# A change to a kernel

A Trainium2 kernel in raw Bass. Each change is traced through the code before it is run; then its result is given, and at the end why.

## The inputs

From the reference program:

~~~python
kernel_name = 'mk_adj_resnorm_d2_adj_256_4e2169'
~~~

The reference program's inputs, by name, type and shape:

~~~text
x: float32 [8, 2048, 256]
adj: int32 [8, 2048, 2048]
L0_gnn_W: float32 [512, 256]
L0_gnn_b: float32 [256]
L1_gnn_W: float32 [4, 256, 64]
L1_gnn_a_src: float32 [4, 5, 64]
L1_gnn_a_dst: float32 [4, 5, 64]
L1_gnn_bias: float32 [4, 64]
L1_gnn_ln_gamma: float32 [4, 64]
L1_gnn_ln_beta: float32 [4, 64]
~~~

## The kernel

This version passes the check below. Parts that the changes do not touch are left out, as marked.

~~~python
from contextlib import ExitStack
import concourse.bass as bass
from concourse import mybir
ALU = mybir.AluOpType
ACT = mybir.ActivationFunctionType
AX = mybir.AxisListType
F32 = mybir.dt.float32
F16 = mybir.dt.float16
BF16 = mybir.dt.bfloat16
I32 = mybir.dt.int32
U32 = mybir.dt.uint32
U8 = mybir.dt.uint8
P = 128
B, N, C = 8, 2048, 256
HEADS, HO = 4, 64
HW = HO + 1
S = 25
JT = N // P
TILES = B * JT
QT = 4
IB = QT * P
QUADS = TILES // QT
BQ = JT // QT
RING = 6
WORD = 16
WORDS = N // WORD
WPT = P // WORD
NIB = 4
TOP = 32
CH = 5
# ... lines 31 to 46 stand in the diff
        return here[0]
    def wait(self, sem, count):
        if count(self.last) <= 0:
# ... lines 50 to 67 stand in the diff
    return quad.q + (u + ahead) // QT, (u + ahead) % QT
class Chain:
    def __init__(self, eng, sem):
        self.eng, self.sem, self.n = eng, sem, 0
    def then(self, instruction):
        self.n += 1
        instruction.then_inc(self.sem, 1)
        self.eng.wait_ge(self.sem, self.n)
# ... lines 76 to 86 stand in the diff
            return ctx.enter_context(nc.sbuf_tensor(name, shape, dt))
        def ps(name, shape, dt):
            return ctx.enter_context(nc.psum_tensor(name, shape, dt))
        def sem(name):
            return ctx.enter_context(nc.semaphore(name))
        id16 = sb("id16", [P, P], F16)
        id32 = sb("id32", [P, P], F32)
        pack = sb("pack", [P, WPT], BF16)
        wordkey = sb("wordkey", [P, WORDS], F32)
# ... lines 96 to 102 stand in the diff
        wcat = sb("wcat", [P, 2, C + 2 * HEADS], F32)
        bias_b = sb("bias_b", [P, C], F32)
        gamma_b = sb("gamma_b", [P, C], F32)
        beta_b = sb("beta_b", [P, C], F32)
        eps0 = sb("eps0", [P, 1], F32)
        eps1 = sb("eps1", [P, 1], F32)
        rowbase = sb("rowbase", [P, TILES], F32)
        adj_sb = sb("adj_sb", [P, N], I32)
        mask_sb = sb("mask_sb", [P, N], F16)
        stage = sb("stage", [P, JT, P], BF16)
        maskT = sb("maskT", [P, RING * JT, IB], U8)
        key_a = sb("key_a", [P, WORDS], F32)
        key_b = sb("key_b", [P, WORDS], F32)
        top = sb("top", [P, TOP], F32)
        topi = sb("topi", [P, TOP], I32)
        part = sb("part", [P, TOP, NIB], I32)
        high = sb("high", [P, TOP], I32)
        value = sb("value", [P, TOP, NIB], F32)
        pad = sb("pad", [P, S], F32)
        lim = [sb(f"lim{p}", [P, 2], F32) for p in range(2)]
        idx = [sb(f"idx{p}", [P, S], U32) for p in range(2)]
        rows = sb("rows", [P, CH, CR * C], F32)
        cmax = sb("cmax", [P, CH, C], F32)
        agg = sb("agg", [P, C], F32)
        xt = [sb(f"xt{p}", [P, C], F32) for p in range(2)]
        xaT = sb("xaT", [P, 4, P], F32)
        r0 = sb("r0", [P, C], F32)
        st0 = sb("st0", [P, 6], F32)
# ... lines 131 to 169 stand in the diff
        s_x = [sem(f"s_xin{p}") for p in range(2)]
        s_mask = sem("s_mask")
# ... lines 172 to 175 left out
        s_keyread = sem("s_keyread")
        s_topk = sem("s_topk")
        s_idx = sem("s_idx")
        s_rows = [sem(f"s_rows{c}") for c in range(CH)]
        s_rfree = sem("s_rfree")
# ... lines 181 to 185 left out
        s_r0 = sem("s_r0")
        s_late = sem("s_late")
# ... lines 188 to 217 stand in the diff
                  (gamma_b[:], gamma.rearrange("h e -> (h e)").partition_broadcast(P)),
                  (beta_b[:], beta.rearrange("h e -> (h e)").partition_broadcast(P)),
                  (rowbase[:], c_base),
                  (dst[:, 0, :].rearrange("p (h e) -> p h e", h=HEADS), a_src[:, 0, :].partition_broadcast(P)),
                  (dst[:, 1, :].rearrange("p (h e) -> p h e", h=HEADS), a_dst[:, 0, :].partition_broadcast(P)),
                  (wcat[:, 0, 0:C].rearrange("p (h e) -> p h e", h=HEADS), w1.rearrange("h (c p) e -> p c h e", p=P)[:, 0]),
                  (wcat[:, 1, 0:C].rearrange("p (h e) -> p h e", h=HEADS), w1.rearrange("h (c p) e -> p c h e", p=P)[:, 1])]
# ... lines 225 to 227 left out
        def _(sp):
            for dst_ap, src in consts:
                sp.dma_start(dst_ap, src).then_inc(s_const, 16)
            sp.dma_start(adj_sb[:], adj_rows[0:P, :]).then_inc(s_adj, 16)
# ... lines 232 to 256 stand in the diff
                if not quad.on(u, 0):
                    return
# ... lines 259 to 266 stand in the diff
                            rows[:, c, r * C:(r + 1) * C], None, x_rows,
                            bass.IndirectOffsetOnAxis(ap=idx[p][:, k:k + 1], axis=0)).then_inc(s_rows[c], 16)
            run_quads(pool, step)
        @block.scalar
        def _(act):
            act.wait_ge(s_const, CONST)
            act.wait_ge(s_setup, 1)
            def transposed(quad, u, g_of):
                qg, ug = after(quad, u, g_of)
                for hf in range(2):
                    quad.wait(s_T, lambda q: 2 * (QT * q + u + g_of) + hf + 1)
                    quad.wait(s_key, lambda q: QT * q + u + g_of)
                    src = pT[hf][:, :].rearrange("p (j i) -> p j i", i=P)
                    nc.scalar.activation(stage[:, hf * HALF:(hf + 1) * HALF, :], src, ACT.Copy).then_inc(s_stage, 1)
# ... lines 281 to 348 stand in the diff
            dve.wait_ge(s_const, CONST)
            for c in range(2):
                for k in range(2):
                    nc.vector.tensor_tensor(r0[:], wcat[:, c, 0:C], dst[:, k, :], ALU.mult).then_inc(s_wa, 1)
                    dve.wait_ge(s_wa, 4 * c + 2 * k + 1)
                    nc.vector.tensor_reduce(wcat[:, c, C + HEADS * k:C + HEADS * (k + 1)],
                                            r0[:].rearrange("p (h e) -> p h e", h=HEADS), axis=AX.X, op=ALU.add).then_inc(s_wa, 1)
                    dve.wait_ge(s_wa, 4 * c + 2 * k + 2)
            nc.vector.memset(r0[:, 0:1], 0.0).then_inc(s_blk, RING)
            nc.vector.memset(r0[:, 1:2], 0.0).then_inc(s_setup, 1)
            def top32(ch):
                a, b = key_a, key_b
                for k in range(0, TOP, 8):
                    ch.then(nc.vector.max(top[:, k:k + 8], a[:]))
# ... lines 363 to 392 stand in the diff
                                                bitmask[:].unsqueeze(1).to_broadcast([P, TOP, NIB]), ALU.bitwise_and))
                ch.then(nc.vector.tensor_tensor(value[:], high[:].unsqueeze(2).to_broadcast([P, TOP, NIB]),
                                                colkey[:].unsqueeze(1).to_broadcast([P, TOP, NIB]), ALU.add))
                ch.then(nc.vector.scalar_tensor_tensor(a3, part[:], 0.0, value[:], ALU.is_gt, ALU.mult))
                top32(ch)
                nc.vector.tensor_scalar(lim[p][:, 0:1], top[:, S:S + 1], 0.0, -BIG, ALU.is_gt, ALU.mult)
                nc.vector.tensor_scalar(lim[p][:, 1:2], top[:, 0:1], 0.0, BIG, ALU.is_gt, ALU.mult)
# ... lines 400 to 433 stand in the diff
                nc.vector.tensor_reduce(cmax[:, c, :], rows[:, c, :].rearrange("p (r f) -> p f r", f=C),
                                        axis=AX.X, op=ALU.max).then_inc(s_rfree, 1)
            def aggregate(quad, u):
                quad.wait(s_rfree, lambda q: CH * (QT * q + u + 2))
                quad.wait(s_xaT, lambda q: QT * q + u)
                ch = Chain(dve, s_maxc)
# ... lines 440 to 514 stand in the diff
            pe.wait_ge(s_const, CONST)
            pe.wait_ge(s_setup, 1)
            def transpose_mask(quad, u, g_of):
                quad.wait(s_mask, lambda q: QT * q + u + g_of + 1)
                for hf in range(2):
                    quad.wait(s_ring, lambda q: 2 * (QT * q + u + g_of - 1) + hf + 1)
                    for j in range(HALF):
                        jt = hf * HALF + j
                        last = nc.tensor.transpose(pT[hf][:, j * P:(j + 1) * P], mask_sb[:, jt * P:(jt + 1) * P], id16[:])
# ... lines 524 to 551 stand in the diff
                last.then_inc(s_xaT, 1)
                quad.wait(s_xaE, lambda q: QT * q + u)
                for c in range(4):
                    nc.tensor.matmul(p_lin, xaT[:, c, :], w0_sb[:, c, :], start=(c == 0), stop=False)
                nc.tensor.matmul(p_lin, ones_row[:], b0_sb[:], start=False, stop=True).then_inc(s_lin, 1)
            def product1(quad, u):
# ... lines 558 to 564 stand in the diff
                    nc.tensor.matmul(p_h, x1T[:, c, :], wcat[:, c, :], start=(c == 0), stop=(c == 1))
# ... lines 566 to 600 stand in the diff
    import numpy as np
# ... lines 602 to 610 stand in the diff
        "id32": (np.eye(P, dtype=np.float32), F32),
        "pack": (pack, BF16),
        "wordkey": (rows((WORDS - 1 - np.arange(WORDS)) * 2.0 ** WORD, np.float32), F32),
# ... lines 614 to 620 stand in the diff
        'L1_gnn_ln_gamma', 'L1_gnn_ln_beta']
_OUTS = [((B, N, C), 'float32')]
def kernel(**inputs):
# ... lines 624 to 630 left out
    for name in _INS:
        a = _np.ascontiguousarray(inputs[name])
        arrays[f"in_{name}_dram"] = a
        args.append(nc.dram_tensor(f"in_{name}_dram", a.shape, _mybir.dt.from_np(a.dtype), kind="ExternalInput").ap())
    for name, (a, dt) in constants().items():
# ... lines 636 to 638 left out
        args.append(nc.dram_tensor(f"const_{name}_dram", a.shape, dt, kind="ExternalInput").ap())
    for i, (shape, dtype) in enumerate(_OUTS):
        dt = _mybir.dt.from_np(_np.dtype(dtype))
        args.append(nc.dram_tensor(f"out_{i}_dram", shape, dt, kind="ExternalOutput").ap())
# ... lines 643 to 645 left out
~~~

## The check

Each version is built for the chip and then run in the instruction-level simulator with its race detector on. The run must end, and the outputs must be finite and agree with the reference within bounds. A version can fail by a data race, a semaphore race, a deadlock, NaN or inf, wrong values, a read of memory that it has not written, or a refusal by the build. The simulator fills memory that was never written with NaN and refuses most reads of bytes that still belong to an earlier tile.

## Change 1, to the kernel above

~~~diff
--- before.py
+++ after.py
@@ -31,16 +31,16 @@
 CR = S // CH
 HALF = JT // 2
 UNITS = JT * 2
+US = UNITS // QT
 UVB = 4
 BIG = 3.0e38
 FIN = QT * (BQ + 1)
-CHUNK_AFTER = [0, 2, 4, 5, 7]
 LN0_EPS = 1e-5
 HEAD_EPS = 1e-6
 LEAK = 0.01
 class Quad:
     def __init__(self, eng, q, first, last):
-        self.eng, self.q, self.first, self.last = eng, q, first, last
+        self.eng, self.q, self.first, self.last, self.par = eng, q, first, last, first // BQ % 2
     def on(self, u, lag):
         here = [0 <= QT * q + u - lag < TILES for q in (self.first, self.last)]
         assert here[0] == here[1]
@@ -50,18 +50,35 @@
             return
         assert count(self.first) > 0
         self.eng.wait_ge(sem, count(self.q))
+    def wait_alone(self, sem, count, go):
+        self.wait(sem, count)
+        if count(self.last) > 0:
+            self.eng.sem_inc(go, 1)
 def run_quads(eng, step):
     def quad(q, first, last):
         for u in range(QT):
             step(Quad(eng, q, first, last), u)
-    for a, b in ((0, 1), (1, BQ), (BQ, BQ + 1), (BQ + 1, BQ + 2), (BQ + 2, QUADS - 1), (QUADS - 1, QUADS),
-                 (QUADS, QUADS + 1), (QUADS + 1, QUADS + BQ), (QUADS + BQ, QUADS + BQ + 1),
-                 (QUADS + BQ + 1, QUADS + BQ + 2)):
-        if b == a + 1:
-            quad(a, a, a)
-        else:
-            with eng.Fori(a, b) as q:
-                quad(q, a, b - 1)
+    def loop(a, b):
+        with eng.Fori(a, b) as q:
+            quad(q, a, b - 1)
+    quad(0, 0, 0)
+    loop(1, BQ - 1)
+    quad(BQ - 1, BQ - 1, BQ - 1)
+    quad(BQ, BQ, BQ)
+    quad(BQ + 1, BQ + 1, BQ + 1)
+    loop(BQ + 2, 2 * BQ)
+    with eng.Fori(1, B // 2 - 1) as pair:
+        for par in range(2):
+            with eng.Fori(0, BQ) as k:
+                quad(pair * (2 * BQ) + (k + par * BQ), (2 + par) * BQ, (B - 4 + par + 1) * BQ - 1)
+    loop(QUADS - 2 * BQ, QUADS - BQ)
+    loop(QUADS - BQ, QUADS - 1)
+    quad(QUADS - 1, QUADS - 1, QUADS - 1)
+    quad(QUADS, QUADS, QUADS)
+    loop(QUADS + 1, QUADS + BQ - 1)
+    quad(QUADS + BQ - 1, QUADS + BQ - 1, QUADS + BQ - 1)
+    quad(QUADS + BQ, QUADS + BQ, QUADS + BQ)
+    quad(QUADS + BQ + 1, QUADS + BQ + 1, QUADS + BQ + 1)
 def projected(quad, u):
     return QT * quad.q + u - 1 if QT * quad.first + u <= TILES + 1 else TILES
 def after(quad, u, ahead):
@@ -76,11 +93,14 @@
     def end(self):
         self.eng.sem_clear(self.sem)
 def layers_program(nc, x, adj, w0, b0, w1, a_src, a_dst, bias1, gamma, beta,
-                   c_id16, c_id32, c_pack, c_wordkey, c_nib, c_mask, c_col, c_sel, c_base, out):
+                   c_id16, c_id32, c_pack, c_wordkey, c_nib, c_mask, c_col, c_base, out):
     x_rows = x.rearrange("b n c -> (b n) c")
     adj_rows = adj.rearrange("b n m -> (b n) m")
     out_rows = out.rearrange("b n c -> (b n) c")
-    x1_dram = nc.dram_tensor("x1_dram", (B * N, C), F32).ap()
+    xh_dram = nc.dram_tensor("xh_dram", (B * N, 2 * C), F32).ap()
+    r_dram = nc.dram_tensor("r_dram", (HEADS, B * N), F32).ap()
+    xh_blocks = xh_dram.rearrange("(m i p) c -> p (m i) c", i=QT, p=P)
+    out_blocks = out_rows.rearrange("(m i p) c -> p (m i) c", i=QT, p=P)
     ctx = ExitStack()
     with ctx:
         def sb(name, shape, dt):
@@ -96,7 +116,6 @@
         nibkey = sb("nibkey", [P, NIB], F32)
         bitmask = sb("bitmask", [P, NIB], I32)
         colkey = sb("colkey", [P, NIB], F32)
-        sel = sb("sel", [HEADS, HEADS, P], F32)
         w0_sb = sb("w0_sb", [P, 4, C], F32)
         b0_sb = sb("b0_sb", [1, C], F32)
         ones_row = sb("ones_row", [1, P], F32)
@@ -131,39 +150,37 @@
         mv0 = sb("mv0", [P, 2], F32)
         sd0 = sb("sd0", [P, 1], F32)
         rs0 = sb("rs0", [P, 1], F32)
-        x1 = [sb(f"x1_{p}", [P, C], F32) for p in range(2)]
+        xh = [sb(f"xh{p}", [P, 2, C], F32) for p in range(2)]
         x1T = sb("x1T", [P, 2, P], F32)
         hs = sb("hs", [P, 2 * JT, HEADS, HW], F32)
-        esT = sb("esT", [HEADS, RING * IB], F32)
-        bj = sb("bj", [P, 2 * JT, HEADS], F32)
-        dj = sb("dj", [P, 2 * JT, HEADS], F32)
-        ndj = sb("ndj", [P, 2 * JT, HEADS], F32)
-        rb = sb("rb", [P, HEADS, IB], F32)
+        qj = sb("qj", [P, 2 * JT, HEADS], F32)
+        dj = sb("dj", [P, HEADS], F32)
+        er = [sb(f"er{p}", [HEADS, P], F32) for p in range(2)]
+        rb = sb("rb", [P, 2, HEADS, IB], F32)
         uv = [sb(f"uv{k}", [P, 2, IB], F32) for k in range(UVB)]
+        sT = sb("sT", [HW, HEADS, IB], F32)
         rden = sb("rden", [P, QT, HEADS], F32)
         dst = sb("dst", [P, QT, C], F32)
-        x1r = [sb(f"x1r{p}", [P, C], F32) for p in range(2)]
-        oh = sb("oh", [P, C], F32)
-        sth = sb("sth", [P, HEADS, 6], F32)
-        mvh = sb("mvh", [P, HEADS, 2], F32)
-        sdh = sb("sdh", [P, HEADS], F32)
-        rsh = sb("rsh", [P, HEADS], F32)
-        stf = sb("stf", [P, 6], F32)
-        mvf = sb("mvf", [P, 2], F32)
+        xr = sb("xr", [P, QT, C], F32)
+        sth = sb("sth", [P, QT * HEADS, 6], F32)
+        mvh = sb("mvh", [P, QT * HEADS, 2], F32)
+        sdh = sb("sdh", [P, QT * HEADS], F32)
+        rsh = sb("rsh", [P, QT * HEADS], F32)
+        stf = sb("stf", [P, QT, 6], F32)
+        mvf = sb("mvf", [P, QT, 2], F32)
+        sdf = sb("sdf", [P, QT], F32)
+        rsf = sb("rsf", [P, QT], F32)
         r1 = sb("r1", [P, 1], F32)
-        sdf = sb("sdf", [P, 1], F32)
-        rsf = sb("rsf", [P, 1], F32)
-        outb = [sb(f"outb{p}", [P, C], F32) for p in range(2)]
         acc = [ps(f"acc{i}", [P, 512], F32) for i in range(QT)]
         pT = [ps(f"pT{i}", [P, HALF * P], F16) for i in range(2)]
         pA = ps("pA", [P, 512], F32)
         pB = ps("pB", [P, 512], F32)
         p_lin, p_key = pB[:, 0:C], pB[:, 384:384 + WORDS]
         p_h = pB[:, 0:C + 2 * HEADS]
+        p_ed = pB[:, C + HEADS:C + 2 * HEADS]
         p_x1T, p_es = pA[:, 0:2 * P], pA[0:HEADS, 2 * P:3 * P]
         s_const = sem("s_const")
-        s_go_pool = sem("s_go_pool")
-        s_go_pe = sem("s_go_pe")
+        s_go = {e: sem(f"s_go_{e}") for e in ("sp", "act", "pool")}
         s_setup = sem("s_setup")
         s_wa = sem("s_wa")
         s_adj = sem("s_adj")
@@ -188,30 +205,34 @@
         s_mv0 = sem("s_mv0")
         s_sd0 = sem("s_sd0")
         s_x1 = sem("s_x1")
-        s_x1st = [sem(f"s_x1store{p}") for p in range(2)]
+        s_xhst = [sem(f"s_xhst{p}") for p in range(2)]
+        s_rst = [sem(f"s_rst{p}") for p in range(2)]
         s_x1T = sem("s_x1T")
         s_x1E = sem("s_x1E")
         s_h = sem("s_h")
         s_proj = sem("s_proj")
         s_ed = sem("s_ed")
-        s_es = sem("s_es")
         s_rb = sem("s_rb")
         s_v = sem("s_v")
         s_u = sem("s_u")
         s_pe = sem("s_pe")
         s_blk = sem("s_blk")
+        s_sT = sem("s_sT")
+        s_back = sem("s_back")
         s_accfree = sem("s_accfree")
         s_norm = sem("s_norm")
-        s_x1r = [sem(f"s_x1load{p}") for p in range(2)]
+        s_hload = sem("s_hload")
+        s_hused = sem("s_hused")
+        s_x1load = sem("s_x1load")
         s_fin = sem("s_fin")
         s_mvh = sem("s_mvh")
         s_sdh = sem("s_sdh")
         s_mvf = sem("s_mvf")
         s_sdf = sem("s_sdf")
         s_out = sem("s_out")
-        s_st = [sem(f"s_st{p}") for p in range(2)]
+        s_st = sem("s_st")
         consts = [(id16[:], c_id16), (id32[:], c_id32), (pack[:], c_pack), (wordkey[:], c_wordkey),
-                  (nibkey[:], c_nib), (bitmask[:], c_mask), (colkey[:], c_col), (sel[:], c_sel),
+                  (nibkey[:], c_nib), (bitmask[:], c_mask), (colkey[:], c_col),
                   (w0_sb[:], w0.rearrange("(c p) o -> p c o", p=P)),
                   (b0_sb[:], b0.rearrange("(a n) -> a n", a=1)),
                   (bias_b[:], bias1.rearrange("h e -> (h e)").partition_broadcast(P)),
@@ -232,25 +253,40 @@
             def step(quad, u):
                 s, p = QT * quad.q + u, u % 2
                 if quad.on(u, -1):
-                    quad.wait(s_mask, lambda q: QT * q + u + 1)
+                    quad.wait_alone(s_mask, lambda q: QT * q + u + 1, s_go["sp"])
                     sp.dma_start(adj_sb[:], adj_rows[bass.ds((s + 1) * P, P), :]).then_inc(s_adj, 16)
                 if quad.on(u, 0):
-                    quad.wait(s_r0, lambda q: QT * q + u - 1)
+                    quad.wait_alone(s_r0, lambda q: QT * q + u - 1, s_go["sp"])
                     sp.dma_start(xt[p][:], x_rows[bass.ds(s * P, P), :]).then_inc(s_x[p], 16)
                 if quad.on(u, 2):
-                    quad.wait(s_x1, lambda q: QT * q + u - 1)
-                    sp.dma_start(x1_dram[bass.ds((s - 2) * P, P), :], x1[p][:]).then_inc(s_x1st[p], 16)
-                if quad.on(u, FIN):
-                    quad.wait(s_out, lambda q: QT * q + u - FIN - 1)
-                    quad.wait(s_x1st[p], lambda q: 16 * (2 * q + (u - FIN) // 2 + 1))
-                    sp.dma_start(x1r[p][:], x1_dram[bass.ds((s - FIN) * P, P), :]).then_inc(s_x1r[p], 16)
-                if quad.on(u, FIN + 1):
-                    quad.wait(s_out, lambda q: QT * q + u - FIN)
-                    sp.dma_start(out_rows[bass.ds((s - FIN - 1) * P, P), :], outb[1 - p][:]).then_inc(s_st[1 - p], 16)
+                    quad.wait_alone(s_proj, lambda q: QT * q + u - 1, s_go["sp"])
+                    sp.dma_start(xh_dram[bass.ds((s - 2) * P, P), :], xh[p][:].rearrange("p a c -> p (a c)")).then_inc(s_xhst[p], 16)
+                    sp.dma_start(r_dram[:, bass.ds((s - 2) * P, P)], er[p][:]).then_inc(s_rst[p], 16)
+                if u == QT - 1 and quad.on(u, QT * BQ - QT):
+                    m = quad.q - BQ + 1
+                    for o in range(2):
+                        quad.wait_alone(s_rst[o], lambda q: 32 * (q - BQ + 2), s_go["sp"])
+                    quad.wait_alone(s_v, lambda q: UNITS * (q - BQ), s_go["sp"])
+                    dst_rb = rb[:, bass.ds(m % 2, 1), :, :].rearrange("p a h i -> p (a h) i")
+                    src_rb = r_dram[:, bass.ds(m * IB, IB)].partition_broadcast(P)
+                    sp.dma_start(dst_rb, src_rb).then_inc(s_rb, 16)
+                fin = quad.on(u, FIN)
+                if u == 0 and quad.on(u, FIN + QT):
+                    quad.wait_alone(s_out, lambda q: q - BQ - 1, s_go["sp"])
+                    sp.dma_start(out_blocks[:, bass.ds((quad.q - BQ - 2) * QT, QT), :], xr[:]).then_inc(s_st, 16)
+                if fin and u == 0:
+                    quad.wait_alone(s_st, lambda q: 16 * (q - BQ - 1), s_go["sp"])
+                    for o in range(2):
+                        quad.wait_alone(s_xhst[o], lambda q: 32 * (q - BQ), s_go["sp"])
+                    sp.dma_start(xr[:], xh_blocks[:, bass.ds((quad.q - BQ - 1) * QT, QT), C:2 * C]).then_inc(s_hload, 16)
+                if fin and u == 2:
+                    quad.wait_alone(s_hused, lambda q: q - BQ, s_go["sp"])
+                    sp.dma_start(xr[:], xh_blocks[:, bass.ds((quad.q - BQ - 1) * QT, QT), 0:C]).then_inc(s_x1load, 16)
             run_quads(sp, step)
+            sp.wait_ge(s_st, 16 * QUADS)
             for p in range(2):
-                sp.wait_ge(s_st[p], 16 * TILES // 2)
-                sp.wait_ge(s_x1st[p], 16 * TILES // 2)
+                sp.wait_ge(s_xhst[p], 16 * TILES // 2)
+                sp.wait_ge(s_rst[p], 16 * TILES // 2)
         @block.gpsimd
         def _(pool):
             def step(quad, u):
@@ -259,8 +295,7 @@
                 p = u % 2
                 quad.wait(s_idx, lambda q: QT * q + u + 1)
                 for c in range(CH):
-                    quad.wait(s_rfree, lambda q: CH * (QT * q + u) + c + 1)
-                    pool.sem_inc(s_go_pool, 1)
+                    quad.wait_alone(s_rfree, lambda q: CH * (QT * q + u) + c + 1, s_go["pool"])
                     for r in range(CR):
                         k = c * CR + r
                         nc.gpsimd.indirect_dma_start(
@@ -281,68 +316,74 @@
                     quad.wait(s_blk, lambda q: q + (u + g_of) // QT + 1)
                     nc.scalar.activation(maskT[:, bass.ds(qg % RING * JT + hf * HALF, HALF), ug * P:(ug + 1) * P],
                                          src, ACT.Copy).then_inc(s_ring, 1)
-            def relu_units(quad, u, part):
-                par = (quad.q - BQ) // BQ % 2 * JT
-                for n in range(part * 4, part * 4 + 4):
-                    jt, hh, k = QT * u + n // 2, n % 2, n % UVB
-                    quad.wait(s_pe, lambda q: UNITS * (q - BQ) + 8 * u + n - UVB + 1)
-                    for i in range(2):
-                        h = 2 * hh + i
-                        last = nc.scalar.activation(uv[k][:, i, :], rb[:, h, :], ACT.Relu,
-                                                    bias=ndj[:, bass.ds(par + jt, 1), h], scale=bj[:, bass.ds(par + jt, 1), h])
-                    last.then_inc(s_v, 1)
+            def scaled(quad, u, n):
+                jt, hh, k = QT * u + n // 2, n % 2, n % UVB
+                quad.wait_alone(s_pe, lambda q: UNITS * (q - BQ) + US * u + n - UVB + 1, s_go["act"])
+                for i in range(2):
+                    h = 2 * hh + i
+                    last = nc.scalar.activation(uv[k][:, i, :], rb[:, bass.ds(quad.q % 2, 1), h, :].rearrange("p a i -> p (a i)"),
+                                                ACT.Copy, scale=qj[:, (1 - quad.par) * JT + jt, h:h + 1])
+                last.then_inc(s_v, 1)
+            def scaled_units(quad, u, a, b):
+                if quad.on(u, QT * BQ):
+                    for n in range(a, b):
+                        scaled(quad, u, n)
             def step(quad, u):
-                s, p = QT * quad.q + u, u % 2
-                if quad.on(u, -1):
-                    transposed(quad, u, 1)
-                att = quad.on(u, QT * BQ)
-                if att and u == 0:
-                    for h in range(HEADS):
-                        quad.wait(s_es, lambda q: HEADS * (q - BQ) + h + 1)
-                        nc.scalar.activation(rb[:, h, :], pA[:, :], ACT.Exp, scale=1.0 - LEAK).then_inc(s_rb, 1)
-                    act.wait_ge(s_rb, HEADS * (quad.q - BQ + 1))
+                if quad.on(u, QT * BQ):
+                    act.wait_ge(s_proj, projected(quad, u))
+                    if u == 0:
+                        quad.wait(s_rb, lambda q: 16 * (q - BQ + 1))
                 if quad.on(u, 1):
                     quad.wait(s_xaT, lambda q: QT * q + u)
                     quad.wait(s_lin, lambda q: QT * q + u - 1)
                     nc.scalar.activation(xaT[:, :, :], pA[:, :].rearrange("p (c i) -> p c i", c=4), ACT.Copy).then_inc(s_xaE, 1)
-                if att:
-                    act.wait_ge(s_proj, projected(quad, u))
-                    relu_units(quad, u, 0)
+                if u == 0 and quad.on(u, FIN):
+                    quad.wait(s_pe, lambda q: UNITS * (q - BQ))
+                    quad.wait(s_back, lambda q: q - BQ - 1)
+                    for h in range(HEADS):
+                        last = nc.scalar.activation(sT[:, h, :], acc[h][0:HW, :], ACT.Copy)
+                    last.then_inc(s_sT, 1)
+                scaled_units(quad, u, 0, 1)
+                if quad.on(u, -1):
+                    transposed(quad, u, 1)
+                scaled_units(quad, u, 1, 3)
                 if quad.on(u, 1):
                     quad.wait(s_mv0, lambda q: QT * q + u)
                     nc.scalar.activation(sd0[:], mv0[:, 1:2], ACT.Sqrt, bias=eps0[:]).then_inc(s_sd0, 1)
-                if att:
-                    relu_units(quad, u, 1)
+                if u == 2 and quad.on(u, FIN):
+                    quad.wait(s_mvh, lambda q: q - BQ)
+                    nc.scalar.activation(sdh[:], mvh[:, :, 1], ACT.Sqrt, bias=eps1[:]).then_inc(s_sdh, 1)
+                scaled_units(quad, u, 3, 5)
                 if quad.on(u, 1):
                     project(quad, u)
-                if quad.on(u, FIN):
-                    quad.wait(s_mvh, lambda q: QT * q + u - FIN + 1)
-                    nc.scalar.activation(sdh[:, :], mvh[:, :, 1], ACT.Sqrt, bias=eps1[:]).then_inc(s_sdh, 1)
-                    quad.wait(s_mvf, lambda q: QT * q + u - FIN + 1)
-                    nc.scalar.activation(sdf[:], mvf[:, 1:2], ACT.Sqrt, bias=eps0[:]).then_inc(s_sdf, 1)
+                scaled_units(quad, u, 5, 8)
+                if u == 3 and quad.on(u, FIN):
+                    quad.wait(s_mvf, lambda q: q - BQ)
+                    nc.scalar.activation(sdf[:], mvf[:, :, 1], ACT.Sqrt, bias=eps0[:]).then_inc(s_sdf, 1)
             def project(quad, u):
+                p = (u - 1) % 2
                 qg, ug = after(quad, u, -1)
                 quad.wait(s_x1T, lambda q: QT * q + u)
                 nc.scalar.activation(x1T[:, :, :], p_x1T.rearrange("p (c i) -> p c i", c=2), ACT.Copy).then_inc(s_x1E, 1)
                 quad.wait(s_h, lambda q: QT * q + u)
                 quad.wait(s_pe, lambda q: UNITS * (q + (u - 1) // QT - BQ))
+                quad.wait(s_rst[p], lambda q: 16 * (2 * q + (u - 1) // 2))
                 t = qg // BQ % 2 * JT + qg % BQ * QT + ug
-                hcopy = nc.scalar.activation(hs[:, bass.ds(t, 1), :, 0:HO],
-                                             pB[:, 0:C].rearrange("p (t h e) -> p t h e", t=1, h=HEADS), ACT.Copy)
-                hcopy.then_inc(s_ed, 1)
-                nc.scalar.activation(esT[:, bass.ds(qg % RING * IB + ug * P, P)], p_es, ACT.Copy).then_inc(s_ed, 1)
-                ed = pB[:, C + HEADS:C + 2 * HEADS]
-                nc.scalar.activation(bj[:, bass.ds(t, 1), :], ed.unsqueeze(1), ACT.Exp).then_inc(s_ed, 1)
-                nc.scalar.activation(dj[:, bass.ds(t, 1), :], ed.unsqueeze(1), ACT.Exp, scale=LEAK).then_inc(s_ed, 1)
-                quad.wait(s_ed, lambda q: 4 * (QT * q + u))
-                nc.scalar.activation(ndj[:, bass.ds(t, 1), :], dj[:, bass.ds(t, 1), :], ACT.Copy, scale=-1.0).then_inc(s_proj, 1)
+                nc.scalar.activation(dj[:], p_ed, ACT.Exp, scale=LEAK).then_inc(s_ed, 1)
+                nc.scalar.activation(qj[:, bass.ds(t, 1), :], p_ed.unsqueeze(1), ACT.Exp, scale=1.0 - LEAK)
+                nc.scalar.activation(er[p][:], p_es, ACT.Exp, scale=1.0 - LEAK)
+                nc.scalar.activation(xh[p][:, 1, :], pB[:, 0:C], ACT.Copy)
+                quad.wait(s_ed, lambda q: QT * q + u)
+                nc.scalar.activation(hs[:, bass.ds(t, 1), :, HO], dj[:].unsqueeze(1), ACT.Copy)
+                for h in range(HEADS):
+                    last = nc.scalar.activation(hs[:, bass.ds(t, 1), h, 0:HO], pB[:, h * HO:(h + 1) * HO].unsqueeze(1), ACT.Copy,
+                                                scale=dj[:, h:h + 1])
+                last.then_inc(s_proj, 1)
             quad0 = Quad(act, 0, 0, 0)
             transposed(quad0, 0, 0)
             run_quads(act, step)
         @block.vector
         def _(dve):
-            for t in range(2 * JT):
-                nc.vector.memset(hs[:, t, :, HO:HW], 1.0)
             nc.vector.memset(ones_row[:], 1.0)
             nc.vector.memset(eps0[:], LN0_EPS)
             nc.vector.memset(eps1[:], HEAD_EPS).then_inc(s_rfree, CH)
@@ -363,30 +404,32 @@
                     if k + 8 < TOP:
                         ch.then(nc.vector.match_replace(b[:], top[:, k:k + 8], a[:], 0.0))
                         a, b = b, a
-            def early(quad, u, g_of):
-                p = (u + g_of) % 2
-                g = QT * quad.q + u + g_of
+            def mask(quad, u, g_of):
                 quad.wait(s_adj, lambda q: 16 * (QT * q + u + g_of + 1))
                 quad.wait(s_T, lambda q: 2 * (QT * q + u + g_of))
                 nc.vector.tensor_scalar(mask_sb[:], adj_sb[:], 0.0, None, ALU.not_equal).then_inc(s_mask, 1)
+            a3, b3 = (k[:].rearrange("p (t n) -> p t n", n=NIB) for k in (key_a, key_b))
+            def search_words(quad, u, g_of, ch):
                 quad.wait(s_key, lambda q: QT * q + u + g_of + 1)
-                ch = Chain(dve, s_topk)
                 ch.then(nc.vector.scalar_tensor_tensor(key_b[:], p_key, 0.0, wordkey[:], ALU.is_gt, ALU.mult))
                 ch.then(nc.vector.tensor_tensor(key_a[:], p_key, key_b[:], ALU.add))
                 nc.vector.memset(pad[:, 0:1], 0.0).then_inc(s_keyread, 1)
                 top32(ch)
+            def search_nibbles(ch):
                 ch.then(nc.vector.tensor_copy(topi[:], top[:]))
                 nc.vector.tensor_scalar(high[:], topi[:], 10, (WORDS - 1) << 6, ALU.logical_shift_right, ALU.bitwise_and)
                 for n in range(NIB):
                     last = nc.vector.tensor_scalar(part[:, :, n], topi[:], WORD - NIB * (n + 1), 15,
                                                    ALU.logical_shift_right, ALU.bitwise_and)
                 ch.then(last)
-                a3, b3 = (k[:].rearrange("p (t n) -> p t n", n=NIB) for k in (key_a, key_b))
                 ch.then(nc.vector.tensor_tensor(value[:], high[:].unsqueeze(2).to_broadcast([P, TOP, NIB]),
                                                 nibkey[:].unsqueeze(1).to_broadcast([P, TOP, NIB]), ALU.add))
                 ch.then(nc.vector.scalar_tensor_tensor(b3, part[:], 0.0, value[:], ALU.is_gt, ALU.mult))
                 ch.then(nc.vector.tensor_tensor(a3, part[:], b3, ALU.add))
                 top32(ch)
+            def search_columns(quad, u, g_of, ch):
+                p = (u + g_of) % 2
+                g = QT * quad.q + u + g_of
                 ch.then(nc.vector.tensor_copy(topi[:], top[:]))
                 nc.vector.tensor_scalar(high[:], topi[:], 2, N - NIB, ALU.logical_shift_right, ALU.bitwise_and)
                 ch.then(nc.vector.tensor_tensor(part[:], topi[:].unsqueeze(2).to_broadcast([P, TOP, NIB]),
@@ -400,34 +443,30 @@
                 ch.then(nc.vector.tensor_scalar(pad[:], top[:, 0:S], 0.0, top[:, 0:1], ALU.is_equal, ALU.mult))
                 ch.then(nc.vector.tensor_tensor(pad[:], pad[:], top[:, 0:S], ALU.add))
                 ch.then(nc.vector.tensor_scalar(pad[:], pad[:], 1.0, -1.0, ALU.max, ALU.mult))
-                ch.then(nc.vector.tensor_scalar(idx[p][:], pad[:], rowbase[:, bass.ds(g, 1)], None, ALU.add))
-                nc.vector.memset(pad[:, 0:1], 0.0).then_inc(s_idx, 1)
+                nc.vector.tensor_scalar(idx[p][:], pad[:], rowbase[:, bass.ds(g, 1)], None, ALU.add).then_inc(s_idx, 1)
                 ch.end()
-            def late(quad, u):
+            def residual(quad, u, ch):
                 p = (u - 1) % 2
                 quad.wait(s_lin, lambda q: QT * q + u)
                 nc.vector.scalar_tensor_tensor(r0[:], p_lin, 0.0, xt[p][:], ALU.max, ALU.add).then_inc(s_r0, 1)
                 quad.wait(s_r0, lambda q: QT * q + u)
-                ch = Chain(dve, s_late)
                 ch.then(nc.vector.bn_stats(st0[:], r0[:]))
                 ch.then(nc.vector.bn_aggr(mv0[:], st0[:]))
                 nc.vector.memset(r1[:], 0.0).then_inc(s_mv0, 1)
+            def norm0(quad, u, ch):
+                p = (u - 1) % 2
                 quad.wait(s_sd0, lambda q: QT * q + u)
                 ch.then(nc.vector.reciprocal(rs0[:], sd0[:]))
                 ch.end()
-                quad.wait(s_x1st[p], lambda q: 16 * (2 * q + (u - 1) // 2))
+                quad.wait(s_xhst[p], lambda q: 16 * (2 * q + (u - 1) // 2))
                 quad.wait(s_x1T, lambda q: QT * q + u - 2)
-                nc.vector.tensor_scalar(x1[p][:], r0[:], mv0[:, 0:1], rs0[:], ALU.subtract, ALU.mult).then_inc(s_x1, 1)
+                nc.vector.tensor_scalar(xh[p][:, 0, :], r0[:], mv0[:, 0:1], rs0[:], ALU.subtract, ALU.mult).then_inc(s_x1, 1)
             def masked(quad, u, n):
-                par = (quad.q - BQ) // BQ % 2 * JT
-                jt, hh, k = QT * u + n // 2, n % 2, n % UVB
-                quad.wait(s_v, lambda q: UNITS * (q - BQ) + 8 * u + n + 1)
-                m = maskT[:, bass.ds((quad.q - BQ) % RING * JT + jt, 1), :].rearrange("p a i -> p (a i)")
-                for i in range(2):
-                    last = nc.vector.scalar_tensor_tensor(uv[k][:, i, :], uv[k][:, i, :],
-                                                          dj[:, bass.ds(par + jt, 1), 2 * hh + i], m, ALU.add, ALU.mult)
-                last.then_inc(s_u, 1)
-                if u == QT - 1 and n == 7:
+                jt, k = QT * u + n // 2, n % UVB
+                quad.wait(s_v, lambda q: UNITS * (q - BQ) + US * u + n + 1)
+                m = maskT[:, bass.ds((quad.q - BQ) % RING * JT + jt, 1), :].to_broadcast([P, 2, IB])
+                nc.vector.scalar_tensor_tensor(uv[k][:], uv[k][:], 1.0, m, ALU.max, ALU.mult).then_inc(s_u, 1)
+                if u == QT - 1 and n == US - 1:
                     nc.vector.memset(r1[:], 0.0).then_inc(s_blk, 1)
             def maximum(quad, u, c):
                 quad.wait(s_rows[c], lambda q: 16 * CR * (QT * q + u + 1))
@@ -440,75 +479,115 @@
                 ch.then(nc.vector.tensor_reduce(agg[:], cmax[:].rearrange("p c f -> p f c"), axis=AX.X, op=ALU.max))
                 nc.vector.tensor_scalar(agg[:], agg[:], lim[u % 2][:, 0:1], lim[u % 2][:, 1:2], ALU.max, ALU.min).then_inc(s_agg, 1)
                 ch.end()
-            def norm(quad):
-                quad.wait(s_pe, lambda q: UNITS * (q - BQ))
+            def divide(quad):
+                quad.wait(s_back, lambda q: q - BQ)
+                quad.wait(s_out, lambda q: q - BQ - 1)
                 ch = Chain(dve, s_norm)
+                sums = [a[:, 0:HEADS * HW].rearrange("p (h e) -> p h e", h=HEADS) for a in acc]
                 for i in range(QT):
-                    sums = acc[i][:, 0:HEADS * HW].rearrange("p (h e) -> p h e", h=HEADS)
-                    last = nc.vector.reciprocal(rden[:, i, :], sums[:, :, HO])
+                    last = nc.vector.reciprocal(rden[:, i, :], sums[i][:, :, HO])
                 ch.then(last)
                 for i in range(QT):
-                    sums = acc[i][:, 0:HEADS * HW].rearrange("p (h e) -> p h e", h=HEADS)
-                    last = nc.vector.tensor_tensor(dst[:, i, :].rearrange("p (h e) -> p h e", h=HEADS), sums[:, :, 0:HO],
+                    last = nc.vector.tensor_tensor(dst[:, i, :].rearrange("p (h e) -> p h e", h=HEADS), sums[i][:, :, 0:HO],
                                                    rden[:, i, :].unsqueeze(2).to_broadcast([P, HEADS, HO]), ALU.mult)
                 ch.then(last)
                 ch.end()
                 nc.vector.memset(r1[:], 0.0).then_inc(s_accfree, 1)
+            heads = dst[:].rearrange("p i (h e) -> p (i h) e", h=HEADS)
+            def per_head(a):
+                return a.unsqueeze(2).to_broadcast([P, QT * HEADS, HO])
+            def per_column(a):
+                return a[:].unsqueeze(1).to_broadcast([P, QT, C])
             def finish(quad, u):
-                p = u % 2
-                m = quad.q - BQ - 1
-                t = m // BQ % 2 * JT + m % BQ * QT + u
                 ch = Chain(dve, s_fin)
-                quad.wait(s_out, lambda q: QT * q + u - FIN)
-                oh3 = oh[:].rearrange("p (h e) -> p h e", h=HEADS)
-                def per_head(a):
-                    return a.unsqueeze(2).to_broadcast([P, HEADS, HO])
-                ch.then(nc.vector.tensor_tensor(oh[:], dst[:, u, :], bias_b[:], ALU.add))
-                ch.then(nc.vector.scalar_tensor_tensor(oh3, oh3, 0.0, hs[:, bass.ds(t, 1), :, 0:HO].rearrange("p a h e -> p (a h) e"),
-                                                       ALU.max, ALU.add))
-                for h in range(HEADS):
-                    last = nc.vector.bn_stats(sth[:, h, :], oh3[:, h, :])
-                ch.then(last)
-                for h in range(HEADS):
-                    last = nc.vector.bn_aggr(mvh[:, h, :], sth[:, h, :])
-                ch.then(last)
-                nc.vector.memset(r1[:], 0.0).then_inc(s_mvh, 1)
-                ch.then(nc.vector.tensor_tensor(oh3, oh3, per_head(mvh[:, :, 0]), ALU.subtract))
-                quad.wait(s_sdh, lambda q: QT * q + u - FIN + 1)
-                ch.then(nc.vector.reciprocal(rsh[:], sdh[:]))
-                ch.then(nc.vector.tensor_tensor(oh3, oh3, per_head(rsh[:]), ALU.mult))
-                ch.then(nc.vector.tensor_tensor(oh[:], oh[:], gamma_b[:], ALU.mult))
-                ch.then(nc.vector.tensor_tensor(oh[:], oh[:], beta_b[:], ALU.add))
-                quad.wait(s_x1r[p], lambda q: 16 * (2 * q + (u - FIN) // 2 + 1))
-                ch.then(nc.vector.tensor_tensor(oh[:], oh[:], x1r[p][:], ALU.add))
-                ch.then(nc.vector.bn_stats(stf[:], oh[:]))
-                ch.then(nc.vector.bn_aggr(mvf[:], stf[:]))
-                nc.vector.memset(r1[:], 0.0).then_inc(s_mvf, 1)
-                quad.wait(s_sdf, lambda q: QT * q + u - FIN + 1)
+                if u == 1:
+                    ch.then(nc.vector.tensor_tensor(dst[:], dst[:], per_column(bias_b), ALU.add))
+                    quad.wait(s_hload, lambda q: 16 * (q - BQ))
+                    ch.then(nc.vector.scalar_tensor_tensor(dst[:], dst[:], 0.0, xr[:], ALU.max, ALU.add))
+                    nc.vector.memset(r1[:], 0.0).then_inc(s_hused, 1)
+                    for h in range(QT * HEADS):
+                        last = nc.vector.bn_stats(sth[:, h, :], heads[:, h, :])
+                    ch.then(last)
+                    for h in range(QT * HEADS):
+                        last = nc.vector.bn_aggr(mvh[:, h, :], sth[:, h, :])
+                    ch.then(last)
+                    nc.vector.memset(r1[:], 0.0).then_inc(s_mvh, 1)
+                if u == 2:
+                    ch.then(nc.vector.tensor_tensor(heads, heads, per_head(mvh[:, :, 0]), ALU.subtract))
+                    quad.wait(s_sdh, lambda q: q - BQ)
+                    ch.then(nc.vector.reciprocal(rsh[:], sdh[:]))
+                    ch.then(nc.vector.tensor_tensor(heads, heads, per_head(rsh[:]), ALU.mult))
+                    ch.then(nc.vector.tensor_tensor(dst[:], dst[:], per_column(gamma_b), ALU.mult))
+                    ch.then(nc.vector.tensor_tensor(dst[:], dst[:], per_column(beta_b), ALU.add))
+                if u == 3:
+                    quad.wait(s_x1load, lambda q: 16 * (q - BQ))
+                    ch.then(nc.vector.tensor_tensor(dst[:], dst[:], xr[:], ALU.add))
+                    for i in range(QT):
+                        last = nc.vector.bn_stats(stf[:, i, :], dst[:, i, :])
+                    ch.then(last)
+                    for i in range(QT):
+                        last = nc.vector.bn_aggr(mvf[:, i, :], stf[:, i, :])
+                    ch.then(last)
+                    nc.vector.memset(r1[:], 0.0).then_inc(s_mvf, 1)
+                if u > 0:
+                    ch.end()
+            def finish_rows(quad):
+                ch = Chain(dve, s_fin)
+                quad.wait(s_sdf, lambda q: q - BQ)
                 ch.then(nc.vector.reciprocal(rsf[:], sdf[:]))
-                quad.wait(s_st[p], lambda q: 16 * (2 * q + (u - FIN) // 2))
-                nc.vector.tensor_scalar(outb[p][:], oh[:], mvf[:, 0:1], rsf[:], ALU.subtract, ALU.mult).then_inc(s_out, 1)
+                for i in range(QT):
+                    last = nc.vector.tensor_scalar(xr[:, i, :], dst[:, i, :], mvf[:, i, 0:1], rsf[:, i:i + 1], ALU.subtract, ALU.mult)
+                last.then_inc(s_out, 1)
                 ch.end()
             def step(quad, u):
-                if u == 0 and quad.on(u, FIN):
-                    norm(quad)
-                if quad.on(u, -1):
-                    early(quad, u, 1)
-                if quad.on(u, 1):
-                    late(quad, u)
-                att, gather = quad.on(u, QT * BQ), quad.on(u, 0)
-                if att:
-                    dve.wait_ge(s_proj, projected(quad, u))
-                for n in range(8):
+                ahead, behind, att, gather, fin = (quad.on(u, lag) for lag in (-1, 1, QT * BQ, 0, FIN))
+                search, later = Chain(dve, s_topk), Chain(dve, s_late)
+                def units(*ns):
                     if att:
-                        masked(quad, u, n)
-                    if gather and n in CHUNK_AFTER:
-                        maximum(quad, u, CHUNK_AFTER.index(n))
+                        for n in ns:
+                            masked(quad, u, n)
+                def maxima(*cs):
+                    if gather:
+                        for c in cs:
+                            maximum(quad, u, c)
+                if ahead:
+                    mask(quad, u, 1)
+                units(0)
+                if behind:
+                    residual(quad, u, later)
+                if fin and u == 0:
+                    divide(quad)
+                units(1)
+                if ahead:
+                    search_words(quad, u, 1, search)
+                if behind:
+                    norm0(quad, u, later)
+                units(2)
+                if ahead:
+                    search_nibbles(search)
+                maxima(0)
+                units(3)
+                if ahead:
+                    search_columns(quad, u, 1, search)
+                maxima(1)
+                units(4)
+                if fin:
+                    finish(quad, u)
+                maxima(2)
+                units(5)
+                maxima(3)
+                units(6)
+                maxima(4)
                 if gather:
                     aggregate(quad, u)
-                if quad.on(u, FIN):
-                    finish(quad, u)
-            early(Quad(dve, 0, 0, 0), 0, 0)
+                if fin and u == QT - 1:
+                    finish_rows(quad)
+                units(7)
+            first, search = Quad(dve, 0, 0, 0), Chain(dve, s_topk)
+            mask(first, 0, 0)
+            search_words(first, 0, 0, search)
+            search_nibbles(search)
+            search_columns(first, 0, 0, search)
             run_quads(dve, step)
         @block.tensor
         def _(pe):
@@ -524,28 +603,22 @@
                     last.then_inc(s_T, 1)
                 quad.wait(s_stage, lambda q: 2 * (QT * q + u + g_of + 1))
                 quad.wait(s_keyread, lambda q: QT * q + u + g_of)
-                quad.wait(s_proj, lambda q: QT * q + u + g_of - 2)
+                quad.wait(s_r0, lambda q: QT * q + u + g_of - 1)
                 for jt in range(JT):
                     last = nc.tensor.matmul(p_key[:, jt * WPT:(jt + 1) * WPT], stage[:, jt, :], pack[:], start=True, stop=True)
                 last.then_inc(s_key, 1)
-            def spread(quad):
-                for h in range(HEADS):
-                    if h == 0:
-                        pe.wait_ge(s_proj, projected(quad, 0))
-                    else:
-                        quad.wait(s_rb, lambda q: HEADS * (q - BQ) + h)
-                    pe.sem_inc(s_go_pe, 1)
-                    nc.tensor.matmul(pA[:, :], sel[:, h, :], esT[:, bass.ds((quad.q - BQ) % RING * IB, IB)],
-                                     start=True, stop=True).then_inc(s_es, 1)
+            def back(quad):
+                quad.wait(s_sT, lambda q: q - BQ)
+                for i in range(QT):
+                    for h in range(HEADS):
+                        last = nc.tensor.transpose(acc[i][:, h * HW:(h + 1) * HW], sT[:, h, i * P:(i + 1) * P], id32[0:HW, 0:HW])
+                last.then_inc(s_back, 1)
             def product0(quad, u):
                 p = (u - 1) % 2
                 quad.wait(s_agg, lambda q: QT * q + u)
                 quad.wait(s_x[p], lambda q: 16 * (2 * q + (u - 1) // 2 + 1))
                 quad.wait(s_proj, lambda q: QT * q + u - 1)
-                if u == 0 and quad.on(u, QT * BQ):
-                    quad.wait(s_rb, lambda q: HEADS * (q - BQ + 1))
-                if quad.on(u, -1):
-                    quad.wait(s_keyread, lambda q: QT * q + u + 2)
+                quad.wait(s_keyread, lambda q: QT * q + u + 1)
                 for c in range(4):
                     src = (xt[p] if c < 2 else agg)[:, c % 2 * P:(c % 2 + 1) * P]
                     last = nc.tensor.transpose(pA[:, c * P:(c + 1) * P], src, id32[:])
@@ -558,7 +631,7 @@
                 p = (u - 1) % 2
                 quad.wait(s_x1, lambda q: QT * q + u)
                 for c in range(2):
-                    last = nc.tensor.transpose(p_x1T[:, c * P:(c + 1) * P], x1[p][:, c * P:(c + 1) * P], id32[:])
+                    last = nc.tensor.transpose(p_x1T[:, c * P:(c + 1) * P], xh[p][:, 0, c * P:(c + 1) * P], id32[:])
                 last.then_inc(s_x1T, 1)
                 quad.wait(s_x1E, lambda q: QT * q + u)
                 for c in range(2):
@@ -566,35 +639,32 @@
                 for c in range(2):
                     last = nc.tensor.matmul(p_es, wcat[:, c, C:C + HEADS], x1T[:, c, :], start=(c == 0), stop=(c == 1))
                 last.then_inc(s_h, 1)
-            def attend(quad, u, part):
-                par = (quad.q - BQ) // BQ % 2 * JT
-                for n in range(4 * part, 4 * part + 4):
+            def attend(quad, u, a, b):
+                if not quad.on(u, QT * BQ):
+                    return
+                for n in range(a, b):
                     jt, hh, k = QT * u + n // 2, n % 2, n % UVB
-                    quad.wait(s_u, lambda q: UNITS * (q - BQ) + 8 * u + n + 1)
+                    quad.wait(s_u, lambda q: UNITS * (q - BQ) + US * u + n + 1)
                     for i in range(2):
                         h = 2 * hh + i
-                        for it in range(QT):
-                            last = nc.tensor.matmul(acc[it][:, h * HW:(h + 1) * HW], uv[k][:, i, it * P:(it + 1) * P],
-                                                    hs[:, bass.ds(par + jt, 1), h, :].rearrange("p a e -> p (a e)"),
-                                                    start=(jt == 0 and h == 0), stop=(jt == JT - 1 and h == HEADS - 1),
-                                                    skip_group_check=True)
+                        last = nc.tensor.matmul(acc[h][0:HW, :], hs[:, (1 - quad.par) * JT + jt, h, :], uv[k][:, i, :],
+                                                start=(jt == 0), stop=(jt == JT - 1))
                     last.then_inc(s_pe, 1)
             def step(quad, u):
-                att = quad.on(u, QT * BQ)
+                if quad.on(u, 1):
+                    product0(quad, u)
+                if u == 0 and quad.on(u, FIN):
+                    back(quad)
                 if quad.on(u, -1):
                     transpose_mask(quad, u, 1)
-                if att and u == 0:
-                    spread(quad)
-                if quad.on(u, 1):
-                    product0(quad, u)
-                if att:
+                if quad.on(u, QT * BQ):
                     if u == 0:
                         quad.wait(s_accfree, lambda q: q - BQ)
                     pe.wait_ge(s_proj, projected(quad, u))
-                    attend(quad, u, 0)
-                    attend(quad, u, 1)
+                attend(quad, u, 0, 3)
                 if quad.on(u, 1):
                     product1(quad, u)
+                attend(quad, u, 3, 8)
             transpose_mask(Quad(pe, 0, 0, 0), 0, 0)
             run_quads(pe, step)
 def constants():
@@ -602,9 +672,6 @@
     j = np.arange(P)
     pack = np.zeros((P, WPT), np.float32)
     pack[j, j // WORD] = 2.0 ** (WORD - 1 - j % WORD)
-    sel = np.zeros((HEADS, HEADS, P), np.float32)
-    for h in range(HEADS):
-        sel[h, h, :] = 1.0
     rows = lambda v, dt: np.tile(np.asarray(v, dt)[None, :], (P, 1))
     return {
         "id16": (np.eye(P, dtype=np.float16), F16),
@@ -614,7 +681,6 @@
         "nibkey": (rows(16.0 * (NIB - 1 - np.arange(NIB)), np.float32), F32),
         "bitmask": (rows(2 ** (NIB - 1 - np.arange(NIB)), np.int32), I32),
         "colkey": (rows(4.0 - np.arange(NIB), np.float32), F32),
-        "sel": (sel, F32),
         "rowbase": (rows((np.arange(TILES) // JT + 1) * float(N), np.float32), F32),
     }
 _INS = ['x', 'adj', 'L0_gnn_W', 'L0_gnn_b', 'L1_gnn_W', 'L1_gnn_a_src', 'L1_gnn_a_dst', 'L1_gnn_bias',
~~~

### Trace

1. The diff, hunk by hunk.
   - Constants, `Quad`, `run_quads`: `US` = 8, `par`, `wait_alone`, and a new split of quads 0..37 with a nested `Fori` over `pair`.
   - Arguments: `c_sel` goes; `x1_dram` becomes `xh_dram` and `r_dram`.
   - SBUF: `sel`, `esT`, `bj`, `ndj`, `x1`, `x1r`, `oh`, `outb` go; `xh`, `qj`, `er`, two-slot `rb`, `sT`, `xr` come; statistics widen to a quad.
   - Semaphores: `s_es`, `s_x1r` go; `s_rst`, `s_sT`, `s_back`, `s_hload`, `s_hused`, `s_x1load`, `s_go` come; `s_st` becomes one.
   - SP: stores `xh` and `er`, loads `rb` by broadcast, moves `xr` per quad.
   - Pool: `wait_alone`.
   - ACT: `scaled` replaces `relu_units`; `sT` copies; new `project`.
   - DVE: `early`/`late` split and interleaved with `units`; `masked` by max with 1.0; `divide`, `finish`, `finish_rows`.
   - PE: `spread` goes, `back` comes, `product0` moves first with a changed `s_keyread` wait, `attend` makes N=512 products into `acc[h]`.
   - Constants: `sel` dropped.

2. Loop split. Trips are 0; 1..2; 3; 4; 5; 6..7; pairs 1 and 2 giving 8..23; 24..27; 28..30; 31; 32; 33..34; 35; 36; 37. None is missing or doubled. Pair, par=0: first 8, last 19; par=1: first 12, last 23. `par` is 0 for quads 8..11, and attention there is on block 1, so `1 - quad.par` = 1 agrees. Quad 4: par 1, slot 0, block 0. The asserts in `on` hold at the edges: lag 1 changes inside quad 32, which stands alone, and lag 12 with u=3 runs from q=3 to q=34.

3. SBUF total. Constants come to 12680. Adding `adj_sb`, `mask_sb`, `stage` and `maskT` gives 78216, search buffers 80964, `rows`, `cmax`, `agg` 112708, `xt`, `xaT`, `r0` and small ones 117868, `xh` 121964, `x1T` 122988, `hs` 156268, `qj`, `dj`, `er` 157820, `rb` 174204, `uv` 190588, `sT` 198780, `rden`, `dst`, `xr` 207036, statistics 207840. The Trainium skill's SBUF page leaves about 208 KiB. It fits with about 5,000 to spare.

4. Is `rb` filled correctly? At q=3, u=3, m=0 and the wait is `32 * (q - BQ + 2)` = 32 on each `s_rst[o]`, two tiles per parity, tiles 0..3. A second DMA on one `s_rst[p]` cannot be in flight: `quad.wait(s_rst[p], lambda q: 16 * (2 * q + (u - 1) // 2))` precedes the next write of `er[p]`. Slot reuse waits for `s_v` at 32*(m-1), which covers attention m-2. At q=32, u=3 no `s_proj` wait remains, but `s_hused` at u=2 follows DVE units of quad 32, which follow ACT's `s_rb` wait. Closed.

5. `xr`: store of quad q-6 waits `s_out`; load of h waits `s_st` 16*(q-5), with stores at quads 6..q; load of x1 waits `s_hused`. `finish_rows` overwrites `xr` after its last read on DVE. Closed.

6. PSUM banks. `acc`: ACT reads after `s_pe` 32*(q-4), `back` after `s_sT`, `divide` after `s_back`, `attend` after `s_accfree`. Each `acc[h]` carries one group with start at jt=0, in its own bank. `pB`: key products wait `s_r0` (4q+u), `product1` waits `s_x1`, which follows `search_words` on DVE, and `p_lin` waits `s_proj` and `s_keyread`. No two engines meet in a bank.

7. Mid-run cycle check, one step with u=0, q=8. PE `product0` needs earlier-step values and `s_xaE`; ACT gives it first. ACT `sT` needs `s_pe` of the last quad. DVE `units(0)` needs `scaled` 0, before `transposed`. `residual` needs `s_lin`. `divide` needs `back`. Key products need `s_r0`. `units(1)` and `units(2)` precede `attend(quad, u, 0, 3)`; `norm0` precedes `product1`; `scaled` 5..7 need PE units 1..3. No cycle.

8. The changed wait in `product0`. Removed: `if quad.on(u, -1):` around `quad.wait(s_keyread, lambda q: QT * q + u + 2)`. Added, with no guard: `quad.wait(s_keyread, lambda q: QT * q + u + 1)`. Question: does the count exist on every step that runs `product0`?
   - Increments: only `nc.vector.memset(pad[:, 0:1], 0.0).then_inc(s_keyread, 1)` in `search_words`. It is called once before `run_quads` (tile 0) and then under `if ahead:`, lag -1, so for s=0..126 (tiles 1..127). Total 128.
   - The preamble gives starting increments to `s_rfree`, `s_blk` and `s_setup`, not to `s_keyread`. `transpose_mask` waits 4q+u+g_of, zero for tile 0, which agrees with a start at zero.
   - First trip, q=0, u=1: wait 2; tiles 0 and 1 were read at the prelude and step 0. Met. Middle, q=10, u=2: wait 43; tiles 0..42. Met. q=31, u=3: wait 128; tile 127 was read in step 126. Met.
   - Last trip: `quad.on(u, 1)` at q=32, u=0 gives 128-1=127 < 128, so `product0` runs. The wait is 4*32+0+1 = 129. The semaphore stops at 128.

9. Can anything save it? `Quad.wait` skips only when the count is at most 0; 129 is not. `s_keyread` is never cleared and no other printed line raises it. The left-out lines near it lie among the semaphore declarations and just before the SP program. PE is therefore held at the start of quad 32.

10. Followers: `s_xaT` stops at 127+... by value, tiles 0..126, that is 127, while ACT at q=32, u=0 waits 128 before its `xaT` copy. DVE `residual` waits `s_lin` 128. SP waits `s_proj` 128 at q=32, u=1. All stop for ever.

11. Other places, briefly. `Chain` clears come after their own last waits; `idx` now raises `s_idx` itself, after the chain wait. `hs` column HO is written by `project` from `dj` before any `attend`. The softmax factor exp(0.01 es) cancels, so the arithmetic holds. `acc`, `sT` and `id32[0:HW, 0:HW]` have agreeing shapes.

12. Ranking. No race or wrong value turned up in the steps before quad 32. The wait for 129 on a semaphore that reaches 128 is certain on every schedule. The forecast is a hang of PE at quad 32, with ACT, DVE and SP behind it.

Verdict before the run: it deadlocks (chance of passing: 3 in 100).

### Result

The version deadlocked.

~~~text
DeadlockException: Deadlock detected!
simulate(): machine quiescent with 45 timeline(s) still parked — deadlock:
  core 0 I-10252: parked on SemWait { wait: SyncWait { sync_type: semaphore, id: 125, ant_name: Some("s_xaT"), wait_mode: sem_ge_imm, wait_value: Some(128), wait_reg: None }, receive_overhead_ns: 4 }
  core 0 I-1438: parked on SemWait { wait: SyncWait { sync_type: semaphore, id: 140, ant_name: Some("s_proj"), wait_mode: sem_ge_imm, wait_value: Some(128), wait_reg: None }, receive_overhead_ns: 0 }
  core 0 I-18394: parked on SemWait { wait: SyncWait { sync_type: semaphore, id: 143, ant_name: Some("s_v"), wait_mode: sem_ge_imm, wait_value: Some(897), wait_reg: None }, receive_overhead_ns: 7 }
  core 0 I-23413: parked on SemWait { wait: SyncWait { sync_type: semaphore, id: 114, ant_name: Some("s_keyread"), wait_mode: sem_ge_imm, wait_value: Some(129), wait_reg: None }, receive_overhead_ns: 29 }
[cut]
~~~

## Trying a fix

Step 8 found it: the message's `s_keyread` wait for 129 is the unguarded one in `product0` at quad 32. Parked behind it are `s_xaT` 128, `s_v` 897 and `s_proj` 128; the list is cut. The repair drops only that trip's wait, hence lag 0.

~~~diff
--- before.py
+++ after.py
@@ -619,5 +619,6 @@
                 quad.wait(s_x[p], lambda q: 16 * (2 * q + (u - 1) // 2 + 1))
                 quad.wait(s_proj, lambda q: QT * q + u - 1)
-                quad.wait(s_keyread, lambda q: QT * q + u + 1)
+                if quad.on(u, 0):
+                    quad.wait(s_keyread, lambda q: QT * q + u + 1)
                 for c in range(4):
                     src = (xt[p] if c < 2 else agg)[:, c % 2 * P:(c % 2 + 1) * P]
~~~

With lag 0 the largest wait is 128 at q=31, u=3, which the semaphore reaches. At q=32, u=0 no new key product precedes `product0`, so the earlier wait still protects `pB`. The old guard, lag -1, would have dropped the needed wait for 128. No space or count changes. The risk is a hidden fault in the drain, quads 32 to 37, which never ran; its printed counts for `s_rb`, `s_back`, `s_out` and `s_st` agree. Chance of passing: 82 in 100.

The patched version passed the check.

The pass confirms that the unguarded wait was the only thing holding the run; the patched version was not run on a chip. The patch cures it: the wait whose count is never reached is gone, and every wait that it keeps asks for a count that the semaphore reaches. The forecast's "the needed wait for 128" is false: `s_agg` 127 already follows `search_words` for tile 127 on DVE, so dropping more trips would do too. "which never ran" is false as well: SP parked at `u` = 1, past its `u` = 0 step of quad 32.

## Why change 1 failed

The deciding rule comes from the code and the message: a count that is never reached holds the engine. Before the change, `if quad.on(u, -1):` ended the waits at step 126, where `QT * q + u + 2` asks for 128, exactly what the semaphore reaches. The change lowered the target by one but let the wait run two steps longer. A chip would hang as well (not run).

The trace in hindsight. The forecast was right. Step 8 decided it, and step 9 closed the escape through `count(self.last) <= 0`.

Step 10 is false where it says "DVE `residual` waits `s_lin` 128": `units(0)` comes before `residual`, so DVE is parked on `s_v` 897, as the message shows. Its `s_xaT` and `s_proj` counts of 128 match the message.

The quad ranges of step 2 and the SBUF total of step 3 hold. The patched version's pass settles the doubts of steps 4 to 7 for the simulator only. Step 9 set aside left-out lines as a likelihood; the message confirms that nothing there raised `s_keyread` to 129.

To carry over. When a guard around a semaphore wait is removed in a skewed pipeline, count the semaphore's total increments and compare them with the wait's value on the last lagging trip, after its producer has stopped.
